# A change to a kernel

A Trainium2 kernel in raw Bass. Each change is traced through the code before it is run; then its result is given, and at the end why.

## The inputs

From the reference program:

~~~python
kernel_name = 'mk_gnn_ffn_d1_gnn_r8_d13a0a'
~~~

The reference program's inputs, by name, type and shape:

~~~text
x: float32 [6250, 256]
src: int32 [206250]
dst: int32 [206250]
edge_type_8: int32 [206250]
node_type_5: int32 [6250]
L0_gnn_basis0: float32 [4, 256, 256]
L0_gnn_comp0: float32 [8, 4]
L0_gnn_root0: float32 [256, 256]
L0_gnn_bias0: float32 [256]
L0_gnn_basis1: float32 [4, 256, 256]
L0_gnn_comp1: float32 [8, 4]
L0_gnn_root1: float32 [256, 256]
L0_gnn_bias1: float32 [256]
L0_gnn_lin_w: float32 [5, 256, 256]
L0_gnn_lin_b: float32 [5, 256]
L0_ffn_gamma: float32 [256]
L0_ffn_beta: float32 [256]
L0_ffn_Wr: float32 [256, 8]
L0_ffn_br: float32 [8]
L0_ffn_W1: float32 [8, 256, 512]
L0_ffn_b1: float32 [8, 512]
L0_ffn_W2: float32 [8, 512, 256]
L0_ffn_b2: float32 [8, 256]
~~~

## The kernel

This version passes the check below. Parts that the changes do not touch are left out, as marked.

~~~python
from contextlib import ExitStack
import math
import concourse.bass as bass
from concourse import mybir
ALU = mybir.AluOpType
ACT = mybir.ActivationFunctionType
AX = mybir.AxisListType
F32 = mybir.dt.float32
BF16 = mybir.dt.bfloat16
I32 = mybir.dt.int32
U32 = mybir.dt.uint32
P = 128
N, D, E, R, NBASIS, TYPES = 6250, 256, 206250, 8, 4, 5
EXPERTS, HID = 8, 512
EPS = 1e-5
HALVES = D // P
HCH = HID // P
BD = 64
SLOTS = BD * R
BLOCKS = -(-N // BD)
PAIRS = -(-N // P)
NPAD = PAIRS * P
LAST = N - (PAIRS - 1) * P
MEAN = E / N
START = 1
RUN = 3
TILES = 18
CAP = TILES * P
EROWS, ECOLS = 125, E // 125
EWINDOWS = E // CAP + 2
PADLEN, PADROWS = EWINDOWS * CAP - E, 6
PADKEY = float(BLOCKS * SLOTS)
GROUP = 7
GROUPS = PAIRS // GROUP
PARTS = 3
MROWS = BLOCKS * SLOTS + 2 * P
MCOLS = D + 1
def tile_windows():
    out = []
    for k in range(TILES):
        a, b = P * k / MEAN, (P * k + P - 1) / MEAN
        spread = 4.5 * math.sqrt(MEAN - 1) / MEAN
        out.append((max(0, math.floor(a - spread * math.sqrt(a) - 0.5)),
                    min(BD, math.ceil(b + spread * math.sqrt(b) + 0.5) + 1)))
    return out
WIN = tile_windows()
HOT_AT = [R * sum(hi - lo for lo, hi in WIN[:k]) for k in range(TILES + 1)]
HOT_MAX = R * max(hi - lo for lo, hi in WIN)
class Chain:
    def __init__(self, eng, sem):
        self.eng, self.sem, self.base, self.n = eng, sem, 0, 0
    def begin(self, base):
        self.base, self.n = base, 0
    def link(self, ins):
        self.n += 1
        ins.then_inc(self.sem, 1)
        self.eng.wait_ge(self.sem, self.base + self.n)
def build(nc, x, src, dst, etype, ntype, basis0, comp0, root0, bias0, basis1, comp1, root1, bias1,
          lin_w, lin_b, gamma, beta, Wr, br, W1, b1, W2, b2, out):
    with ExitStack() as ctx:
        def sb(name, shape, dt):
            return ctx.enter_context(nc.sbuf_tensor(name, shape, dt))
        def sem(name):
            return ctx.enter_context(nc.semaphore(name))
        def dram(name, shape, dt):
            return nc.dram_tensor(name, shape, dt, kind="Internal").ap()
        key_d = dram("key_d", (EWINDOWS * CAP,), F32)
        src_d = dram("src_d", (EWINDOWS * CAP,), F32)
        table = [dram("table0", (NPAD, PARTS * D), BF16), dram("table1", (NPAD, PARTS * D), BF16)]
        idx_d = dram("idx_d", (P, BLOCKS, TILES), I32)
        rel_d = dram("rel_d", (P, BLOCKS, TILES), F32)
        inv_d = dram("inv_d", (BLOCKS, SLOTS), F32)
        featT = sb("featT", [P, HALVES, NPAD], F32)
        slot = sb("slot", [P, TILES, PARTS * D], BF16)
        wrel = sb("wrel", [P, R, HALVES, D], F32)
        scaled = sb("scaled", [P, HALVES, R, P], F32)
        basis = scaled[:, :, :, :].rearrange("p a r n -> p (a r n)").rearrange(
            "p (b k e) -> p b k e", b=NBASIS, k=HALVES)
        ffn_w = sb("ffn_w", [P, HALVES * EXPERTS * HID + EXPERTS * HCH * D], F32)
        w1_sb = ffn_w[:, 0:HALVES * EXPERTS * HID].rearrange("p (e k h) -> p e k h", e=EXPERTS, k=HALVES)
        w2_sb = ffn_w[:, HALVES * EXPERTS * HID:].rearrange("p (e c d) -> p e c d", e=EXPERTS, c=HCH)
        linw_sb = sb("linw_sb", [P, TYPES, HALVES, D], F32)
        root_sb = sb("root_sb", [P, HALVES, D], F32)
        wr_sb = sb("wr_sb", [P, HALVES, EXPERTS], F32)
# ... lines 85 to 92 left out
        ident = sb("ident", [P, P], F32)
        ones_b = sb("ones_b", [P, P], BF16)
        ones_f = sb("ones_f", [P, P], F32)
# ... lines 96 to 115 left out
        idle = sb("idle", [P, 1], F32)
# ... lines 117 to 126 left out
        o = sb("o", [P, D], F32)
        def carve(t, at, n):
            return t[:, at:at + n]
        GW = GROUP * D
        xg = [carve(ffn_w, i * GW, GW).rearrange("p (t d) -> p t d", t=GROUP) for i in range(2)]
# ... lines 132 to 141 left out
        early = slot[:, :, :].rearrange("p t d -> p (t d)").bitcast(F32)
# ... lines 143 to 149 left out
        rel_all = hot[:, :, :].rearrange("p a c -> p (a c)").bitcast(F32)[:, 0:BLOCKS * TILES].rearrange(
            "p (b t) -> p b t", t=TILES)
        padt = [inv[0:PADROWS, :, :].rearrange("p a c -> p (a c)")[:, 0:PADLEN // PADROWS],
                act[0:PADROWS, :, :, :].rearrange("p a c n -> p (a c n)")[:, 0:PADLEN // PADROWS]]
        limit_col = sb("limit_col", [P, 1], F32)
        limit_row = x1[:, 0:BLOCKS]
        before = x1[:, P:P + BLOCKS]
        found = sb("found", [P, 4], F32)
        row_i = sb("row_i", [P, 1], I32)
        start_i = sb("start_i", [P, 1], I32)
        bank = [ctx.enter_context(nc.psum_tensor(f"bank{i}", [P, 512], F32)) for i in range(8)]
        S = bank[0:2]
        T, T2, C = bank[2], bank[3], bank[4]
        HP = bank[4:6]
        YP = bank[6:8]
        raw_in = [sem(f"raw_in{i}") for i in range(3)]
        s_const = sem("s_const")
        weights_in = sem("weights_in")
        basis_in = [sem(f"basis_in{i}") for i in range(2)]
        ffn_in = sem("ffn_in")
# ... lines 170 to 172 left out
        s_count = sem("s_count")
        row_ready = sem("row_ready")
        rows_in = sem("rows_in")
        start_ready = sem("start_ready")
        win_in = sem("win_in")
        win_rel = sem("win_rel")
        win_T = sem("win_T")
        win_copied = sem("win_copied")
        tables_ready = sem("tables_ready")
        tables_out = sem("tables_out")
        pool_waited = sem("pool_waited")
        s_dve = sem("s_dve")
        s_wrel = sem("s_wrel")
        xg_in = [sem(f"xg_in{i}") for i in range(2)]
        g_stat = sem("g_stat")
        g_norm = sem("g_norm")
        g_var = sem("g_var")
        g_std = sem("g_std")
        ln_var = sem("ln_var")
        ln_std = sem("ln_std")
        margin_done = sem("margin_done")
# ... lines 194 to 200 left out
        g_out = [sem(f"g_out{i}") for i in range(2)]
        idx_in = [sem(f"idx_in{i}") for i in range(2)]
        gathered = [sem(f"gathered{k}") for k in range(TILES)]
        used = {k: sem(f"used{k}") for k in range(RUN - 1, TILES, RUN)}
        hot_ready = sem("hot_ready")
        sc_ready = sem("sc_ready")
# ... lines 207 to 214 left out
        parts_out = sem("parts_out")
# ... lines 216 to 228 left out
        wfT_done = sem("wfT_done")
        h_ps = sem("h_ps")
        h_act = sem("h_act")
        y_ps = sem("y_ps")
        y_acc = sem("y_acc")
        b2_ps = sem("b2_ps")
        o_done = sem("o_done")
        out_done = sem("out_done")
        N_WEIGHTS = 12
        def summed(eng, G, h, back=0):
            eng.wait_ge(used[TILES - 1], G * 2 + (START + h + 1 - back))
        block = ctx.enter_context(nc.Block())
        x_g = x[0:(GROUPS - 1) * GROUP * P, :].rearrange("(g t p) d -> g p t d", t=GROUP, p=P)
        tab_g = table[0].rearrange("(g t p) d -> g p t d", t=GROUP, p=P)
        tab_p = table[1].rearrange("(g p) d -> g p d", p=P)
        inv_p = inv_d.rearrange("(g a) s -> g a s", a=2)
        @block.sync
        def _(sp):
            for q in (relu_done, rest_done, o_done, mid_done, lo_done, znT_done, lin_acc, *used.values()):
                sp.sem_inc(q, START)
            for i, a in enumerate((dst, etype, src)):
                sp.dma_start(raw[:, i, :], a.rearrange("(p c) -> p c", p=EROWS)).then_inc(raw_in[i], 16)
            def load_group(i, g):
                if not isinstance(g, int) or g >= 2:
                    sp.wait_ge(g_norm, g - 1)
                if isinstance(g, int) and g == GROUPS - 1:
                    base = g * GROUP * P
                    sp.dma_start(xg[i][:, 0:GROUP - 1, :], x[base:base + (GROUP - 1) * P, :].rearrange(
                        "(t p) d -> p t d", p=P)).then_inc(xg_in[i], 16)
                    sp.dma_start(xg[i][0:LAST, GROUP - 1, :], x[N - LAST:N, :]).then_inc(xg_in[i], 16)
                else:
                    src_ap = x_g[g] if isinstance(g, int) else x_g[bass.ds(g, 1), :, :, :].rearrange(
                        "a p t d -> (a p) t d")
                    sp.dma_start(xg[i], src_ap).then_inc(xg_in[i], 16)
            load_group(0, 0)
            load_group(1, 1)
# ... lines 265 to 284 left out
            def store_group(i, g):
                sp.wait_ge(g_hi, g + 1)
                sp.wait_ge(g_mid, g + 1)
                sp.wait_ge(g_lo, g + 1)
                dst_ap = tab_g[g] if isinstance(g, int) else tab_g[bass.ds(g, 1), :, :, :].rearrange(
                    "a p t d -> (a p) t d")
                sp.dma_start(dst_ap, gparts[i].rearrange("p t q d -> p t (q d)")).then_inc(g_out[i], 16)
            with sp.Fori(0, (GROUPS - 1) // 2 - 1) as g2:
                for i in range(2):
                    store_group(i, g2 * 2 + i)
                    load_group(i, g2 * 2 + i + 2)
            store_group(0, GROUPS - 3)
            load_group(0, GROUPS - 1)
            store_group(1, GROUPS - 2)
            store_group(0, GROUPS - 1)
            sp.wait_ge(tables_ready, 1)
            sp.dma_start(idx_d, idx_all[:, :, :]).then_inc(tables_out, 16)
            sp.dma_start(rel_d, rel_all).then_inc(tables_out, 16)
            sp.wait_ge(tables_out, 32)
            def load_edges(h, G, p):
                summed(sp, G, h, back=2)
                b = p * 2 + h
                cut = bass.ds(b, 1)
                sp.dma_start(idx[:, h, :], idx_d[:, cut, :].rearrange("p a t -> p (a t)")).then_inc(idx_in[h], 16)
                sp.dma_start(rel[:, h, :], rel_d[:, cut, :].rearrange("p a t -> p (a t)")).then_inc(idx_in[h], 16)
            def store_inv(p):
                sp.wait_ge(sc_ready, p * 2 + 2)
                sp.dma_start(inv_p[bass.ds(p, 1), :, :], inv[0:1, :, :]).then_inc(inv_out, 16)
            for h in range(2):
                load_edges(h, 0, 0)
            with sp.Fori(1, PAIRS) as p:
                for h in range(2):
                    load_edges(h, p, p)
                store_inv(p - 1)
            store_inv(PAIRS - 1)
            for i in range(2):
                sp.wait_ge(g_out[i], 16 * (4 - i))
            sp.wait_ge(g_Tc, GROUPS)
            sp.dma_start(w1_sb.rearrange("p e k h -> p (e k) h"),
# ... lines 324 to 332 left out
            def load_inv(h, G, p):
                sp.wait_ge(sc_ready, (G * 2 + h) - 1)
                sp.dma_start(inv[:, h, :], inv_p[bass.ds(p, 1), h, :].rearrange(
                    "a s -> (a s)").partition_broadcast(P)).then_inc(inv_in[h], 16)
            def load_nodes(p, n=P):
                sp.wait_ge(lin_acc, START + 6 * p)
                at = bass.ds(p * P, n)
                sp.dma_start(xcur[0:n, :], x[at, :]).then_inc(node_in, 16)
                sp.dma_start(ntcol[0:n, :], ntype[at].rearrange("(p a) -> p a", a=1)).then_inc(node_in, 16)
                sp.dma_start(ntrow[:, 0:n], ntype[at].partition_broadcast(TYPES)).then_inc(node_in, 16)
            for h in range(2):
                load_edges(h, PAIRS, 0)
                load_inv(h, PAIRS, 0)
            with sp.Fori(1, PAIRS) as p:
                for h in range(2):
                    load_edges(h, p + PAIRS, p)
                    load_inv(h, p + PAIRS, p)
                load_nodes(p - 1)
            load_nodes(PAIRS - 1, LAST)
            sp.wait_ge(out_done, 16 * PAIRS)
        @block.gpsimd
        def _(gp):
            def plain():
                gp.sem_inc(pool_waited, 1)
            gp.memset(padt[0], PADKEY)
            gp.memset(padt[1], 0.0).then_inc(s_const, 1)
# ... lines 359 to 369 left out
            gp.iota(pid[:, :], [[0, 1]], base=0, channel_multiplier=1, allow_small_or_imprecise_dtypes=True)
            gp.memset(ident[:, :], 0.0).then_inc(s_const, 1)
            gp.wait_ge(s_const, 2)
            gp.affine_select(out=ident[:, :], in_=ident[:, :], compare_op=ALU.not_equal, fill=1.0, base=0,
                             pattern=[[-1, P]], channel_multiplier=1).then_inc(s_const, 1)
            gp.wait_ge(row_ready, 1)
            gp.wait_ge(edges_out, 64)
            gp.indirect_dma_start(out=rows, out_offset=None, in_=key_d[0:E].rearrange("(p c) -> p c", c=ECOLS),
                                  in_offset=bass.IndirectOffsetOnAxis(ap=row_i[0:BLOCKS, 0:1], axis=0)).then_inc(rows_in, 16)
            gp.wait_ge(start_ready, 1)
            for i, a in enumerate((key_d, src_d)):
                gp.indirect_dma_start(out=win[:, i, :], out_offset=None,
                                      in_=a.rearrange("(p c) -> p c", c=CAP),
                                      in_offset=bass.IndirectOffsetOnAxis(ap=start_i[0:BLOCKS, 0:1], axis=1)).then_inc(win_in, 16)
            def mid(i, g):
                gp.wait_ge(g_rest, g + 1)
                gp.wait_ge(g_out[i], 16 * ((g - i) // 2) if isinstance(g, int) else 8 * (g - i))
                gp.tensor_copy(gparts[i][:, :, 1, :], grest).then_inc(g_mid, 1)
            mid(0, 0)
            mid(1, 1)
            with gp.Fori(1, (GROUPS - 1) // 2) as g2:
                for i in range(2):
                    gp.wait_ge(g_rest, g2 * 2 + i + 1)
                    gp.wait_ge(g_out[i], g2 * 16)
                    plain()
                    gp.tensor_copy(gparts[i][:, :, 1, :], grest).then_inc(g_mid, 1)
            mid(0, GROUPS - 1)
            def gathers(layer, G):
                blocks = [gp.snap(G * 2 + (START + h)) for h in range(2)]
                for h in range(2):
                    n = blocks[h]
                    gp.wait_ge(idx_in[h], G * 32 + 32)
                    for k in range(TILES):
                        if k % RUN == 0:
                            gp.wait_ge(used[k + RUN - 1], n)
                            plain()
                        gp.indirect_dma_start(out=slot[:, k, :], out_offset=None, in_=table[layer],
                                              in_offset=bass.IndirectOffsetOnAxis(ap=idx[:, h, k:k + 1], axis=0)).then_inc(gathered[k], 16)
            for i in range(2):
                gp.wait_ge(g_out[i], 16 * (4 - i))
            with gp.Fori(0, PAIRS) as p:
                gathers(0, p)
            gp.wait_ge(parts_out, 16 * PAIRS)
            with gp.Fori(PAIRS, 2 * PAIRS) as p:
                gathers(1, p)
        @block.scalar
        def _(act_):
            sc = nc.scalar
            def norm_group(i, g):
                act_.wait_ge(g_var, g + 1)
                sc.activation(gvar[:, :], gvar[:, :], ACT.Sqrt, bias=eps_col[:, :]).then_inc(g_std, 1)
                act_.wait_ge(g_stat, g + 1)
                if not isinstance(g, int) or g >= 2:
                    act_.wait_ge(g_Tc, g - 1)
# ... lines 424 to 429 left out
                if not isinstance(g, int) or g >= 2:
                    act_.wait_ge(g_out[i], 8 * (g - i))
                sc.activation(gparts[i][:, :, 0, :], xn[i], ACT.Copy).then_inc(g_hi, 1)
                for j in range(4):
# ... lines 434 to 446 left out
            act_.wait_ge(weights_in, 16 * N_WEIGHTS)
            def relu(layer, G, p):
                act_.wait_ge(tr_done, G + 1)
                if layer == 0:
                    act_.wait_ge(hT_done, p)
                    act_.wait_ge(feat_saved, p)
                for k in range(HALVES):
                    last = sc.activation(hcur[:, k, :], T[:, k * P:(k + 1) * P], ACT.Relu,
                                         bias=bias_sb[layer][:, k:k + 1])
                last.then_inc(relu_done, 1)
            def publish(p):
                act_.wait_ge(hT_done, p + 1)
                act_.wait_ge(parts_out, p * 16)
                sc.activation(parts[:, 0, :], T2[:, 0:D], ACT.Copy).then_inc(hi_done, 1)
                act_.wait_ge(rest_done, START + p + 1)
                sc.activation(parts[:, 1, :], rest[:, :], ACT.Copy).then_inc(mid_done, 1)
                act_.wait_ge(lo_done, START + p + 1)
                act_.wait_ge(mid_done, START + p + 1)
                act_.dma_start(tab_p[bass.ds(p, 1), :, :].rearrange("a p d -> (a p) d"),
                               parts[:, :, :].rearrange("p q d -> p (q d)")).then_inc(parts_out, 16)
            relu(0, 0, 0)
            publish(0)
# ... lines 469 to 471 left out
            def dense(p, n=P):
# ... lines 473 to 484 left out
                for e in range(EXPERTS):
# ... lines 486 to 492 left out
                    if e == 4:
                        act_.wait_ge(wfT_ps, p + 1)
                        sc.activation(wfT[:, :], T2[0:EXPERTS, 256:256 + P], ACT.Copy).then_inc(wfT_done, 1)
                act_.wait_ge(o_done, START + p + 1)
                act_.dma_start(out[bass.ds(p * P, n), :], o[0:n, :]).then_inc(out_done, 16)
            dense(0)
            with act_.Fori(1, PAIRS - 1) as p:
                dense(p)
            dense(PAIRS - 1, LAST)
            act_.wait_ge(out_done, 16 * PAIRS)
        @block.vector
        def _(dve):
            v = nc.vector
            ch = Chain(dve, s_dve)
            def plain():
                v.memset(idle[:, :], 0.0)
            dve.wait_ge(s_const, 3)
            for i in range(3):
                dve.wait_ge(raw_in[i], 16)
            v.scalar_tensor_tensor(out=edge_f[:, 0, :], in0=raw[:, 0, :], scalar=float(R), in1=raw[:, 1, :],
                                   op0=ALU.mult, op1=ALU.add).then_inc(edges_f, 1)
            v.tensor_copy(edge_f[:, 1, :], raw[:, 2, :]).then_inc(edges_f, 1)
            dve.wait_ge(edges_f, 2)
            v.tensor_scalar(before[0:EROWS, :], limit_row[0:EROWS, :], edge_f[:, 0, 0:1], None,
                            ALU.is_gt).then_inc(s_before, 1)
            dve.wait_ge(s_count, 1)
            B = slice(0, BLOCKS)
            ch.link(v.tensor_scalar(found[B, 0:1], T[B, 0:1], -1.0, 0.0, ALU.add, ALU.max))
            v.tensor_copy(row_i[B, :], found[B, 0:1]).then_inc(row_ready, 1)
            dve.wait_ge(rows_in, 16)
            ch.link(v.tensor_scalar(rows, rows, limit_col[B, 0:1], None, ALU.is_lt))
            ch.link(v.tensor_reduce(found[B, 1:2], rows, AX.X, ALU.add))
            ch.link(v.scalar_tensor_tensor(out=found[B, 2:3], in0=found[B, 0:1], scalar=float(ECOLS),
                                           in1=found[B, 1:2], op0=ALU.mult, op1=ALU.add))
            v.tensor_copy(start_i[B, :], found[B, 2:3]).then_inc(start_ready, 1)
            def group(i, g):
                dve.wait_ge(xg_in[i], 8 * (g - i) + 16 + (16 if isinstance(g, int) and g == GROUPS - 1 else 0))
# ... lines 530 to 541 left out
                v.scalar_tensor_tensor(out=gshift[:, i, :], in0=gmv[:, :, 0], scalar=-1.0,
                                       in1=grstd[:, i, :], op0=ALU.mult, op1=ALU.mult).then_inc(g_stat, 1)
                dve.wait_ge(g_hi, g + 1)
                dve.wait_ge(g_mid, g)
                dve.wait_ge(g_lo, g)
                v.tensor_tensor(grest, xn[i], gparts[i][:, :, 0, :], ALU.subtract).then_inc(g_rest, 1)
                dve.wait_ge(g_mid, g + 1)
                v.tensor_tensor(gparts[i][:, :, 2, :], grest, gparts[i][:, :, 1, :],
                                ALU.subtract).then_inc(g_lo, 1)
            GL = 3
            ch0 = ch.n
# ... lines 553 to 562 left out
            v.tensor_scalar(win[:, 0, :], win[:, 0, :], limit_col[B, 0:1], None,
                            ALU.subtract).then_inc(win_rel, 1)
            for j in range(TILES // 2):
                dve.wait_ge(win_T, j + 1)
                for a in range(2):
                    k = 2 * j + a
                    pb = bank[4 + j % 2][:, a * 256:a * 256 + BLOCKS]
                    pi = bank[4 + j % 2][:, a * 256 + P:a * 256 + P + BLOCKS]
                    v.tensor_scalar(rel_all[:, :, k], pb, float(-R * WIN[k][0]), None, ALU.add)
                    last = v.tensor_copy(idx_all[:, :, k], pi)
                last.then_inc(win_copied, 1)
            dve.wait_ge(win_copied, TILES // 2)
            v.memset(found[:, 3:4], 0.0).then_inc(tables_ready, 1)
            def relations(layer):
                dve.wait_ge(basis_in[layer], 16 * (layer + 1))
                for b in range(NBASIS):
                    for r in range(R):
                        s = comp_sb[layer][:, r * NBASIS + b:r * NBASIS + b + 1]
                        if b == 0:
                            last = v.tensor_scalar(wrel[:, r, :, :], basis[:, b, :, :], s, None, ALU.mult)
                        else:
                            last = v.scalar_tensor_tensor(out=wrel[:, r, :, :], in0=basis[:, b, :, :], scalar=s,
                                                          in1=wrel[:, r, :, :], op0=ALU.mult, op1=ALU.add)
                    ch.link(last) if b < NBASIS - 1 else last.then_inc(s_wrel, 1)
            def one_hots(h, G):
                dve.wait_ge(idx_in[h], G * 32 + 32)
                summed(dve, G, h, back=2)
                for k in range(TILES):
                    w = HOT_AT[k + 1] - HOT_AT[k]
                    last = v.tensor_scalar(hot[:, h, HOT_AT[k]:HOT_AT[k + 1]], iota_b[:, 0:w],
                                           rel[:, h, k:k + 1], None, ALU.is_equal)
                last.then_inc(hot_ready, 1)
            def scale(layer, h, G, p):
                summed(dve, G, h)
                iv = inv[:, h, :]
# ... lines 598 to 604 left out
                for k in range(HALVES):
                    last = v.tensor_tensor(
                        scaled[:, k, :, h * BD:(h + 1) * BD].rearrange("p r n -> p n r"),
                        S[k][:, :].rearrange("p (n r) -> p n r", r=R),
                        iv.rearrange("p (n r) -> p n r", r=R), ALU.mult)
                last.then_inc(sc_ready, 1)
            def save(p):
                dve.wait_ge(relu_done, START + p + 1)
                v.tensor_copy(featT[:, :, bass.ds(p * P, P)], hcur[:, :, :]).then_inc(feat_saved, 1)
                dve.wait_ge(hi_done, p + 1)
                dve.wait_ge(mid_done, START + p)
                dve.wait_ge(lo_done, START + p)
                v.tensor_tensor(rest[:, :], T2[:, 0:D], parts[:, 0, :], ALU.subtract).then_inc(rest_done, 1)
                dve.wait_ge(mid_done, START + p + 1)
                v.tensor_tensor(parts[:, 2, :], rest[:, :], parts[:, 1, :], ALU.subtract).then_inc(lo_done, 1)
            def layer_norm(dst_, src_, count):
                plain()
                ch.link(v.bn_stats(stats[:, :], src_))
                plain()
                v.bn_aggr(mv[:, :], stats[:, :]).then_inc(ln_var, 1)
                dve.wait_ge(ln_std, count)
                ch.link(v.reciprocal(rstd[:, :], std[:, :]))
                return v.tensor_scalar(dst_, src_, mv[:, 0:1], rstd[:, 0:1], ALU.subtract, ALU.mult)
            def typed(p):
                dve.wait_ge(node_in, p * 48 + 48)
                v.tensor_scalar(tmask[:, :], iota8[:, 0:TYPES], ntcol[:, 0:1], None, ALU.is_equal)
                v.tensor_scalar(tmaskT[:, :], ntrow[:, :], pid[0:TYPES, 0:1], None,
                                ALU.is_equal).then_inc(mask_done, 1)
                dve.wait_ge(mask_done, p + 1)
                dve.wait_ge(o_done, START + p)
                for j in range(TYPES + 1):
# ... lines 636 to 638 left out
                    v.scalar_tensor_tensor(out=x1[:, :], in0=YP[j % 2][:, 0:D], scalar=s, in1=acc[:, :],
                                           op0=ALU.mult, op1=ALU.add).then_inc(lin_acc, 1)
                    dve.wait_ge(lin_acc, START + p * 6 + j + 1)
                dve.wait_ge(znT_done, START + p)
                ch.link(layer_norm(zn[:, :], x1[:, :], p * 2 + 1))
                layer_norm(zn[:, :], zn[:, :], p * 2 + 2).then_inc(zn_done, 1)
            def route(p):
# ... lines 646 to 652 left out
                v.tensor_copy(topf[:, :], topi[:, 0:2])
                v.tensor_tensor(soft[:, 0:1], top[:, 0:1], top[:, 1:2], ALU.subtract).then_inc(margin_done, 1)
                dve.wait_ge(tanh_done, p + 1)
                v.tensor_scalar(soft[:, 2:3], soft[:, 1:2], 0.5, 0.5, ALU.mult, ALU.add)
                ch.link(v.tensor_scalar(soft[:, 3:4], soft[:, 1:2], -0.5, 0.5, ALU.mult, ALU.add))
                v.tensor_scalar(wfull[:, 0, :], iota8[:, :], topf[:, 0:1], soft[:, 2:3], ALU.is_equal, ALU.mult)
                ch.link(v.tensor_scalar(wfull[:, 1, :], iota8[:, :], topf[:, 1:2], soft[:, 3:4],
                                        ALU.is_equal, ALU.mult))
                v.tensor_tensor(wfull[:, 0, :], wfull[:, 0, :], wfull[:, 1, :], ALU.add).then_inc(wf_done, 1)
                dve.wait_ge(wf_done, p + 1)
            def mix(p):
                for e in range(EXPERTS):
                    dve.wait_ge(y_ps, p * EXPERTS + e + 1)
                    acc = x1 if e == 0 else o
                    v.scalar_tensor_tensor(out=o[:, :], in0=YP[e % 2][:, 0:D], scalar=wfull[:, 0, e:e + 1],
                                           in1=acc[:, :], op0=ALU.mult, op1=ALU.add).then_inc(y_acc, 1)
                    dve.wait_ge(y_acc, p * EXPERTS + e + 1)
                dve.wait_ge(b2_ps, p + 1)
                v.tensor_tensor(o[:, :], o[:, :], T[:, 0:D], ALU.add).then_inc(o_done, 1)
            def layer_steps(layer):
                g0 = layer * PAIRS
                one_hots(0, g0)
                one_hots(1, g0)
                scale(layer, 0, g0, 0)
                one_hots(0, g0 + 1)
                scale(layer, 1, g0, 0)
                one_hots(1, g0 + 1)
                base = ch.base + ch.n
                def body(p, more=True):
                    G = p + g0
                    scale(layer, 0, G, p)
                    if more:
                        one_hots(0, G + 1)
                    if layer == 0:
                        scale(layer, 1, G, p)
                        if more:
                            one_hots(1, G + 1)
                        save(p - 1)
                    else:
                        typed(p - 1)
                        scale(layer, 1, G, p)
                        if more:
                            one_hots(1, G + 1)
                        route(p - 1)
                        mix(p - 1)
                per = 4 if layer == 0 else 5 + 4
                with dve.Fori(1, PAIRS - 1) as p:
                    ch.begin(p * per + (base - per))
                    body(p)
                    assert ch.n == per, ch.n
                ch.begin(base + per * (PAIRS - 2))
                body(PAIRS - 1, more=False)
                if layer == 0:
                    save(PAIRS - 1)
                else:
                    typed(PAIRS - 1)
                    route(PAIRS - 1)
                    mix(PAIRS - 1)
            dve.wait_ge(weights_in, 16 * N_WEIGHTS)
            dve.wait_ge(tables_out, 32)
            relations(0)
            layer_steps(0)
            relations(1)
            layer_steps(1)
        @block.tensor
        def _(pe):
            t = nc.tensor
            pe.wait_ge(s_const, 3)
            pe.wait_ge(s_before, 1)
            t.matmul(T[0:BLOCKS, 0:1], before[0:EROWS, :], ones_f[0:EROWS, 0:1], start=True,
                     stop=True).then_inc(s_count, 1)
            def turn_group(i, g):
                pe.wait_ge(g_norm, g + 1)
                pe.wait_ge(g_Tc, g)
                for j in range(4):
                    n = min(4, 2 * GROUP - 4 * j) // 2
                    for k in range(HALVES):
                        for a in range(n):
                            last = t.transpose(bank[j][:, (k * n + a) * P:(k * n + a + 1) * P],
                                               xn[i][:, 2 * j + a, k * P:(k + 1) * P], ident[:, :])
                    last.then_inc(g_T, 1)
# ... lines 734 to 741 left out
            for j in range(TILES // 2):
                if j >= 2:
                    pe.wait_ge(win_copied, j - 1)
                for a in range(2):
                    k = 2 * j + a
                    t.transpose(bank[4 + j % 2][:, a * 256:a * 256 + BLOCKS], win[:, 0, k * P:(k + 1) * P],
                                ident[0:BLOCKS, 0:BLOCKS])
                    last = t.transpose(bank[4 + j % 2][:, a * 256 + P:a * 256 + P + BLOCKS],
                                       win[:, 1, k * P:(k + 1) * P], ident[0:BLOCKS, 0:BLOCKS])
                last.then_inc(win_T, 1)
            pe.wait_ge(win_copied, TILES // 2)
            def aggregate(layer, h, G):
                pe.wait_ge(hot_ready, G * 2 + h + 1)
                pe.wait_ge(sc_ready, G * 2 + h)
                full = pe.snap(G * 32 + (h * 16 + 16)) if not isinstance(G, int) else G * 32 + h * 16 + 16
                for k in range(TILES):
                    lo, hi = WIN[k]
                    oh = hot[:, h, HOT_AT[k]:HOT_AT[k + 1]]
                    pe.wait_ge(gathered[k], full)
                    if layer == 0:
                        t.matmul(C[:, R * lo:R * hi], ones_b[:, :], oh, start=(k == 0), stop=(k == TILES - 1),
                                 skip_group_check=True)
                    for f in range(HALVES):
                        for q in range(PARTS):
                            last = t.matmul(S[f][:, R * lo:R * hi],
                                            slot[:, k, q * D + f * P:q * D + (f + 1) * P], oh,
                                            start=(k == 0 and q == 0), stop=(k == TILES - 1 and q == PARTS - 1),
                                            skip_group_check=True)
                    if k % RUN == RUN - 1:
                        last.then_inc(used[k], 1)
            def transform(layer, G, p):
                pe.wait_ge(sc_ready, G * 2 + 2)
                if layer == 0:
                    pe.wait_ge(relu_done, START + p)
                else:
                    pe.wait_ge(o_done, START + p)
                for o_ in range(HALVES):
                    n = 0
                    for k in range(HALVES):
                        t.matmul(T[:, o_ * P:(o_ + 1) * P], root_sb[:, k, o_ * P:(o_ + 1) * P],
                                 featT[:, k, bass.ds(p * P, P)], start=(k == 0), stop=False)
                        for r in range(R):
                            n += 1
                            last = t.matmul(T[:, o_ * P:(o_ + 1) * P], wrel[:, r, k, o_ * P:(o_ + 1) * P],
                                            scaled[:, k, r, :], start=False, stop=(n == R * HALVES))
                last.then_inc(tr_done, 1)
            def turn(p):
                pe.wait_ge(relu_done, START + p + 1)
                pe.wait_ge(rest_done, START + p)
                for k in range(HALVES):
                    last = t.transpose(T2[:, k * P:(k + 1) * P], hcur[:, k, :], ident[:, :])
                last.then_inc(hT_done, 1)
            def typed(p):
                pe.wait_ge(relu_done, START + p + (PAIRS + 1))
                pe.wait_ge(mask_done, p + 1)
                for j in range(TYPES + 1):
                    if j >= 2:
                        pe.wait_ge(lin_acc, START + p * 6 + (j - 1))
                    Y = YP[j % 2][:, 0:D]
# ... lines 801 to 806 left out
            def experts(p):
# ... lines 808 to 812 left out
                for k in range(HALVES):
                    t.matmul(T[:, 0:EXPERTS], xnT[:, k, :], wr_sb[:, k, :], start=(k == 0), stop=False)
                t.matmul(T[:, 0:EXPERTS], ones_f[0:1, :], br_sb[:, :], start=False, stop=True).then_inc(lg_done, 1)
                def up(e):
                    if e >= 2:
                        pe.wait_ge(h_act, p * EXPERTS + (e - 1))
                    for c in range(HCH):
                        for k in range(HALVES):
                            last = t.matmul(HP[e % 2][:, c * P:(c + 1) * P], w1_sb[:, e, k, c * P:(c + 1) * P],
                                            xnT[:, k, :], start=(k == 0), stop=(k == HALVES - 1))
                    last.then_inc(h_ps, 1)
                def down(e):
                    pe.wait_ge(h_act, p * EXPERTS + (e + 1))
                    if e >= 2:
                        pe.wait_ge(y_acc, p * EXPERTS + (e - 1))
                    else:
                        pe.wait_ge(lin_acc, START + p * 6 + 6)
                    for c in range(HCH):
                        last = t.matmul(YP[e % 2][:, 0:D], act[:, e % 2, c, :], w2_sb[:, e, c, :],
                                        start=(c == 0), stop=(c == HCH - 1))
                    last.then_inc(y_ps, 1)
                up(0)
                up(1)
                for e in range(EXPERTS):
                    down(e)
                    if e + 2 < EXPERTS:
                        up(e + 2)
                    if e == 1:
                        pe.wait_ge(wf_done, p + 1)
                        t.transpose(T2[0:EXPERTS, 256:256 + P], wfull[:, 0, :], ident[:, :]).then_inc(wfT_ps, 1)
                    if e == 5:
                        pe.wait_ge(wfT_done, p + 1)
                        t.matmul(T[:, 0:D], wfT[:, :], b2_sb[:, :], start=True, stop=True).then_inc(b2_ps, 1)
            pe.wait_ge(g_Tc, GROUPS)
            pe.wait_ge(weights_in, 16 * N_WEIGHTS)
            aggregate(0, 0, 0)
            aggregate(0, 1, 0)
            pe.wait_ge(s_wrel, 1)
            with pe.Fori(1, PAIRS) as p:
                aggregate(0, 0, p)
                transform(0, p - 1, p - 1)
                aggregate(0, 1, p)
                turn(p - 1)
            transform(0, PAIRS - 1, PAIRS - 1)
            turn(PAIRS - 1)
            aggregate(1, 0, PAIRS)
            aggregate(1, 1, PAIRS)
            pe.wait_ge(s_wrel, 2)
            pe.wait_ge(basis_in[1], 32)
            pe.wait_ge(ffn_in, 48)
            pe.wait_ge(feat_saved, PAIRS)
            with pe.Fori(1, PAIRS) as p:
                aggregate(1, 0, p + PAIRS)
                transform(1, p + (PAIRS - 1), p - 1)
                typed(p - 1)
# ... lines 868 to 872 left out
_INS = ['x', 'src', 'dst', 'edge_type_8', 'node_type_5', 'L0_gnn_basis0', 'L0_gnn_comp0', 'L0_gnn_root0',
# ... lines 874 to 876 left out
def kernel(**inputs):
# ... lines 878 to 883 left out
    for name in _INS:
        a = _np.ascontiguousarray(inputs[name])
        arrays[f"in_{name}_dram"] = a
        args.append(nc.dram_tensor(f"in_{name}_dram", a.shape, _mybir.dt.from_np(a.dtype), kind="ExternalInput").ap())
    args.append(nc.dram_tensor("out_0_dram", (N, D), _mybir.dt.float32, kind="ExternalOutput").ap())
# ... lines 889 to 892 left out
~~~

## The check

Each version is built for the chip and then run in the instruction-level simulator with its race detector on. The run must end, and the outputs must be finite and agree with the reference within bounds. A version can fail by a data race, a semaphore race, a deadlock, NaN or inf, wrong values, a read of memory that it has not written, or a refusal by the build. The simulator fills memory that was never written with NaN and refuses most reads of bytes that still belong to an earlier tile.

## Change 1, to the kernel above

~~~diff
--- before.py
+++ after.py
@@ -33,7 +33,10 @@
 GROUP = 7
 GROUPS = PAIRS // GROUP
 PARTS = 3
-MROWS = BLOCKS * SLOTS + 2 * P
+MROWS = (BLOCKS + 1) * SLOTS
+SPARE = BLOCKS * SLOTS + P
+STEPS = -(-E // P)
+QUADS = SLOTS // P
 MCOLS = D + 1
 def tile_windows():
     out = []
@@ -70,6 +73,7 @@
         idx_d = dram("idx_d", (P, BLOCKS, TILES), I32)
         rel_d = dram("rel_d", (P, BLOCKS, TILES), F32)
         inv_d = dram("inv_d", (BLOCKS, SLOTS), F32)
+        sums_d = dram("sums_d", (MROWS, MCOLS), F32)
         featT = sb("featT", [P, HALVES, NPAD], F32)
         slot = sb("slot", [P, TILES, PARTS * D], BF16)
         wrel = sb("wrel", [P, R, HALVES, D], F32)
@@ -157,6 +161,22 @@
         found = sb("found", [P, 4], F32)
         row_i = sb("row_i", [P, 1], I32)
         start_i = sb("start_i", [P, 1], I32)
+        MW = QUADS * MCOLS
+        sums_sb = [carve(early, i * MW, MW).rearrange("p (q c) -> p q c", q=QUADS) for i in range(2)]
+        zeros = carve(early, 2 * MW, MW)
+        g_rows = carve(early, 3 * MW, PARTS * D // 2).bitcast(BF16)
+        g_sum = carve(early, 3 * MW + 384, MCOLS)
+        same = carve(early, 3 * MW + 648, P // 2).bitcast(BF16)
+        below = carve(early, 3 * MW + 712, P)
+        before_me = carve(early, 3 * MW + 840, P)
+        g_key = carve(early, 3 * MW + 968, 1)
+        g_srcf = carve(early, 3 * MW + 969, 1)
+        g_src = carve(early, 3 * MW + 970, 1).bitcast(I32)
+        g_dest = carve(early, 3 * MW + 971, 1).bitcast(I32)
+        g_tmp = carve(early, 3 * MW + 972, 3)
+        spare_row = carve(early, 3 * MW + 975, 1)
+        in_window = xg[0].rearrange("p t d -> p (t d)")[:, 0:BLOCKS * TILES].rearrange("p (b t) -> p b t", t=TILES)
+        general_i = sb("general_i", [1, 1], I32)
         bank = [ctx.enter_context(nc.psum_tensor(f"bank{i}", [P, 512], F32)) for i in range(8)]
         S = bank[0:2]
         T, T2, C = bank[2], bank[3], bank[4]
@@ -179,8 +199,11 @@
         win_T = sem("win_T")
         win_copied = sem("win_copied")
         tables_ready = sem("tables_ready")
+        same_ready = sem("same_ready")
+        s_general = sem("s_general")
         tables_out = sem("tables_out")
         pool_waited = sem("pool_waited")
+        sp_waited = sem("sp_waited")
         s_dve = sem("s_dve")
         s_wrel = sem("s_wrel")
         xg_in = [sem(f"xg_in{i}") for i in range(2)]
@@ -235,8 +258,26 @@
         o_done = sem("o_done")
         out_done = sem("out_done")
         N_WEIGHTS = 12
+        matched = sem("matched")
+        matched_sum = sem("matched_sum")
+        general_known = sem("general_known")
+        zeros_made = sem("zeros_made")
+        below_made = sem("below_made")
+        sums_cleared = sem("sums_cleared")
+        edge_in = sem("edge_in")
+        edge_idx = sem("edge_idx")
+        key_row = sem("key_row")
+        dest_ready = sem("dest_ready")
+        edge_rows = sem("edge_rows")
+        edge_sum = sem("edge_sum")
+        edge_sum_out = sem("edge_sum_out")
+        added = sem("added")
+        sums_in = [sem(f"sums_in{i}") for i in range(2)]
         def summed(eng, G, h, back=0):
             eng.wait_ge(used[TILES - 1], G * 2 + (START + h + 1 - back))
+        def is_general(eng):
+            eng.wait_ge(general_known, 1)
+            return eng.value_load(general_i[0:1, 0:1], min_val=0, max_val=1)
         block = ctx.enter_context(nc.Block())
         x_g = x[0:(GROUPS - 1) * GROUP * P, :].rearrange("(g t p) d -> g p t d", t=GROUP, p=P)
         tab_g = table[0].rearrange("(g t p) d -> g p t d", t=GROUP, p=P)
@@ -301,15 +342,42 @@
             sp.dma_start(idx_d, idx_all[:, :, :]).then_inc(tables_out, 16)
             sp.dma_start(rel_d, rel_all).then_inc(tables_out, 16)
             sp.wait_ge(tables_out, 32)
+            general = is_general(sp)
+            def plain():
+                sp.sem_inc(sp_waited, 1)
             def load_edges(h, G, p):
                 summed(sp, G, h, back=2)
+                plain()
                 b = p * 2 + h
+                with sp.If(general):
+                    sp.dma_start(sums_sb[h], sums_d[bass.ds(b * SLOTS, SLOTS), :].rearrange(
+                        "(q p) c -> p q c", p=P)).then_inc(sums_in[h], 16)
+                with sp.Else():
+                    load_tables(h, b)
+            def general_sums(layer):
+                sp.wait_ge(zeros_made, layer + 1)
+                with sp.Fori(layer * (BLOCKS + 1), (layer + 1) * (BLOCKS + 1)) as b:
+                    at = b - layer * (BLOCKS + 1)
+                    sp.dma_start(sums_d[bass.ds(at * SLOTS, SLOTS), :].rearrange("(p q) c -> p (q c)", p=P),
+                                 zeros).then_inc(sums_cleared, 16)
+                    sp.wait_ge(sums_cleared, b * 16 + 16)
+                    plain()
+                with sp.Fori(0, STEPS) as i:
+                    for v, a in ((g_key, key_d), (g_srcf, src_d)):
+                        sp.dma_start(v, a[bass.ds(i * P, P)].rearrange("(p a) -> p a", a=1)).then_inc(edge_in, 16)
+                    sp.wait_ge(added, i * 16 + (layer * STEPS * 16 + 16))
+                    plain()
+            def load_tables(h, b):
                 cut = bass.ds(b, 1)
                 sp.dma_start(idx[:, h, :], idx_d[:, cut, :].rearrange("p a t -> p (a t)")).then_inc(idx_in[h], 16)
                 sp.dma_start(rel[:, h, :], rel_d[:, cut, :].rearrange("p a t -> p (a t)")).then_inc(idx_in[h], 16)
             def store_inv(p):
                 sp.wait_ge(sc_ready, p * 2 + 2)
                 sp.dma_start(inv_p[bass.ds(p, 1), :, :], inv[0:1, :, :]).then_inc(inv_out, 16)
+            with sp.If(general):
+                for i in range(2):
+                    sp.wait_ge(g_out[i], 16 * (4 - i))
+                general_sums(0)
             for h in range(2):
                 load_edges(h, 0, 0)
             with sp.Fori(1, PAIRS) as p:
@@ -340,6 +408,9 @@
                 sp.dma_start(xcur[0:n, :], x[at, :]).then_inc(node_in, 16)
                 sp.dma_start(ntcol[0:n, :], ntype[at].rearrange("(p a) -> p a", a=1)).then_inc(node_in, 16)
                 sp.dma_start(ntrow[:, 0:n], ntype[at].partition_broadcast(TYPES)).then_inc(node_in, 16)
+            with sp.If(general):
+                sp.wait_ge(parts_out, 16 * PAIRS)
+                general_sums(1)
             for h in range(2):
                 load_edges(h, PAIRS, 0)
                 load_inv(h, PAIRS, 0)
@@ -405,13 +476,41 @@
                             plain()
                         gp.indirect_dma_start(out=slot[:, k, :], out_offset=None, in_=table[layer],
                                               in_offset=bass.IndirectOffsetOnAxis(ap=idx[:, h, k:k + 1], axis=0)).then_inc(gathered[k], 16)
+            def general_sums(layer):
+                gp.memset(zeros, 0.0)
+                gp.memset(below, 0.0).then_inc(zeros_made, 1)
+                gp.wait_ge(zeros_made, layer + 1)
+                gp.iota(spare_row, [[0, 1]], base=SPARE, channel_multiplier=1,
+                        allow_small_or_imprecise_dtypes=True)
+                gp.affine_select(out=below, in_=below, compare_op=ALU.is_ge, fill=1.0, base=0,
+                                 pattern=[[1, P]], channel_multiplier=-1).then_inc(below_made, 1)
+                with gp.Fori(0, STEPS) as i:
+                    n = i + layer * STEPS
+                    gp.wait_ge(edge_idx, n + 1)
+                    plain()
+                    gp.indirect_dma_start(out=g_rows, out_offset=None, in_=table[layer],
+                                          in_offset=bass.IndirectOffsetOnAxis(ap=g_src, axis=0)).then_inc(edge_rows, 16)
+                    gp.wait_ge(dest_ready, n + 1)
+                    plain()
+                    gp.wait_ge(edge_sum_out, n + 1)
+                    plain()
+                    gp.indirect_dma_start(out=sums_d, out_offset=bass.IndirectOffsetOnAxis(ap=g_dest, axis=0),
+                                          in_=g_sum, in_offset=None, compute_op=ALU.add).then_inc(added, 16)
+                    gp.wait_ge(added, n * 16 + 16)
+                    plain()
             for i in range(2):
                 gp.wait_ge(g_out[i], 16 * (4 - i))
-            with gp.Fori(0, PAIRS) as p:
-                gathers(0, p)
-            gp.wait_ge(parts_out, 16 * PAIRS)
-            with gp.Fori(PAIRS, 2 * PAIRS) as p:
-                gathers(1, p)
+            general = is_general(gp)
+            with gp.If(general):
+                general_sums(0)
+                gp.wait_ge(parts_out, 16 * PAIRS)
+                general_sums(1)
+            with gp.Else():
+                with gp.Fori(0, PAIRS) as p:
+                    gathers(0, p)
+                gp.wait_ge(parts_out, 16 * PAIRS)
+                with gp.Fori(PAIRS, 2 * PAIRS) as p:
+                    gathers(1, p)
         @block.scalar
         def _(act_):
             sc = nc.scalar
@@ -504,6 +603,7 @@
         def _(dve):
             v = nc.vector
             ch = Chain(dve, s_dve)
+            chg = Chain(dve, s_general)
             def plain():
                 v.memset(idle[:, :], 0.0)
             dve.wait_ge(s_const, 3)
@@ -572,7 +672,37 @@
                     last = v.tensor_copy(idx_all[:, :, k], pi)
                 last.then_inc(win_copied, 1)
             dve.wait_ge(win_copied, TILES // 2)
-            v.memset(found[:, 3:4], 0.0).then_inc(tables_ready, 1)
+            ch.begin(ch.base + ch.n)
+            ch.link(v.tensor_scalar(in_window, rel_all, 0.0, None, ALU.is_ge))
+            for k in range(TILES):
+                last = v.scalar_tensor_tensor(out=in_window[:, :, k], in0=rel_all[:, :, k],
+                                              scalar=float(HOT_AT[k + 1] - HOT_AT[k]), in1=in_window[:, :, k],
+                                              op0=ALU.is_lt, op1=ALU.mult)
+            ch.link(last)
+            v.tensor_reduce(found[:, 3:4], in_window, AX.XY, ALU.add).then_inc(matched, 1)
+            dve.wait_ge(matched_sum, 1)
+            v.tensor_scalar(general_i[:, :], T[0:1, 1:2], float(E), None, ALU.is_lt).then_inc(general_known, 1)
+            v.memset(idle[:, :], 0.0).then_inc(tables_ready, 1)
+            general = is_general(dve)
+            def general_sums(layer):
+                dve.wait_ge(below_made, layer + 1)
+                with dve.Fori(0, STEPS) as i:
+                    n = i + layer * STEPS
+                    chg.begin(n * 3)
+                    dve.wait_ge(edge_in, n * 32 + 32)
+                    v.tensor_copy(g_src, g_srcf).then_inc(edge_idx, 1)
+                    dve.wait_ge(key_row, n + 1)
+                    chg.link(v.tensor_scalar(same, T[:, 0:P], g_key, None, ALU.is_equal))
+                    chg.link(v.tensor_tensor(before_me, same, below, ALU.mult))
+                    v.tensor_reduce(g_tmp[:, 0:1], before_me, AX.X, ALU.add).then_inc(same_ready, 1)
+                    dve.wait_ge(same_ready, n + 1)
+                    v.tensor_scalar(g_tmp[:, 1:2], g_tmp[:, 0:1], 0.5, None, ALU.is_lt)
+                    chg.link(v.tensor_tensor(g_tmp[:, 2:3], g_key, spare_row, ALU.subtract))
+                    v.scalar_tensor_tensor(out=g_dest, in0=g_tmp[:, 2:3], scalar=g_tmp[:, 1:2], in1=spare_row,
+                                           op0=ALU.mult, op1=ALU.add).then_inc(dest_ready, 1)
+                    dve.wait_ge(edge_sum, n + 1)
+                    v.tensor_copy(g_sum, T2[:, 0:MCOLS]).then_inc(edge_sum_out, 1)
+                    assert chg.n == 3
             def relations(layer):
                 dve.wait_ge(basis_in[layer], 16 * (layer + 1))
                 for b in range(NBASIS):
@@ -585,6 +715,11 @@
                                                           in1=wrel[:, r, :, :], op0=ALU.mult, op1=ALU.add)
                     ch.link(last) if b < NBASIS - 1 else last.then_inc(s_wrel, 1)
             def one_hots(h, G):
+                with dve.If(general):
+                    pass
+                with dve.Else():
+                    one_hots_fast(h, G)
+            def one_hots_fast(h, G):
                 dve.wait_ge(idx_in[h], G * 32 + 32)
                 summed(dve, G, h, back=2)
                 for k in range(TILES):
@@ -710,8 +845,12 @@
                     mix(PAIRS - 1)
             dve.wait_ge(weights_in, 16 * N_WEIGHTS)
             dve.wait_ge(tables_out, 32)
+            with dve.If(general):
+                general_sums(0)
             relations(0)
             layer_steps(0)
+            with dve.If(general):
+                general_sums(1)
             relations(1)
             layer_steps(1)
         @block.tensor
@@ -750,9 +889,38 @@
                                        win[:, 1, k * P:(k + 1) * P], ident[0:BLOCKS, 0:BLOCKS])
                 last.then_inc(win_T, 1)
             pe.wait_ge(win_copied, TILES // 2)
+            pe.wait_ge(matched, 1)
+            t.matmul(T[0:1, 1:2], found[:, 3:4], ones_f[:, 0:1], start=True, stop=True).then_inc(matched_sum, 1)
+            general = is_general(pe)
+            def general_sums(layer):
+                with pe.Fori(0, STEPS) as i:
+                    n = i + layer * STEPS
+                    pe.wait_ge(edge_in, n * 32 + 32)
+                    t.matmul(T[:, 0:P], g_key.broadcast_to([P, P]), ident[:, :], start=True,
+                             stop=True).then_inc(key_row, 1)
+                    pe.wait_ge(same_ready, n + 1)
+                    pe.wait_ge(edge_rows, n * 16 + 16)
+                    t.matmul(T2[:, D:MCOLS], same, ones_b[:, 0:1], start=True, stop=True)
+                    for q in range(PARTS):
+                        last = t.matmul(T2[:, 0:D], same, g_rows[:, q * D:(q + 1) * D], start=(q == 0),
+                                        stop=(q == PARTS - 1))
+                    last.then_inc(edge_sum, 1)
             def aggregate(layer, h, G):
+                pe.wait_ge(sc_ready, G * 2 + h)
+                with pe.If(general):
+                    pe.wait_ge(sums_in[h], G * 16 + 16)
+                    for q in range(QUADS):
+                        at = slice(q * P, (q + 1) * P)
+                        if layer == 0:
+                            t.matmul(C[:, at], sums_sb[h][:, q, D:MCOLS].broadcast_to([P, P]), ident[:, :],
+                                     start=True, stop=True)
+                        for f in range(HALVES):
+                            last = t.transpose(S[f][:, at], sums_sb[h][:, q, f * P:(f + 1) * P], ident[:, :])
+                    last.then_inc(used[TILES - 1], 1)
+                with pe.Else():
+                    aggregate_fast(layer, h, G)
+            def aggregate_fast(layer, h, G):
                 pe.wait_ge(hot_ready, G * 2 + h + 1)
-                pe.wait_ge(sc_ready, G * 2 + h)
                 full = pe.snap(G * 32 + (h * 16 + 16)) if not isinstance(G, int) else G * 32 + h * 16 + 16
                 for k in range(TILES):
                     lo, hi = WIN[k]
@@ -845,6 +1013,8 @@
                         t.matmul(T[:, 0:D], wfT[:, :], b2_sb[:, :], start=True, stop=True).then_inc(b2_ps, 1)
             pe.wait_ge(g_Tc, GROUPS)
             pe.wait_ge(weights_in, 16 * N_WEIGHTS)
+            with pe.If(general):
+                general_sums(0)
             aggregate(0, 0, 0)
             aggregate(0, 1, 0)
             pe.wait_ge(s_wrel, 1)
@@ -855,6 +1025,8 @@
                 turn(p - 1)
             transform(0, PAIRS - 1, PAIRS - 1)
             turn(PAIRS - 1)
+            with pe.If(general):
+                general_sums(1)
             aggregate(1, 0, PAIRS)
             aggregate(1, 1, PAIRS)
             pe.wait_ge(s_wrel, 2)
~~~

### Trace

1. The diff, in order.
- Constants: MROWS, SPARE, STEPS, QUADS.
- DRAM: sums_d. SBUF: views of `early`, in_window over xg[0], and a new [1,1] tensor general_i.
- New semaphores and `is_general`, which waits on general_known and loads a register.
- SP: load_edges splits on general; general_sums added.
- Pool: general_sums added; gathers move under Else.
- Vector: in_window, a reduce into found[:, 3:4], a read of T[0:1, 1:2], general_i, then tables_ready; general_sums; one_hots wrapped in If.
- Tensor: a matmul into T[0:1, 1:2] (bank 2), general_sums, and aggregate split with its sc_ready wait moved first.

2. Sizes. BLOCKS = 98, SLOTS = 512, TILES = 18, QUADS = 4, MW = 1028. The `early` view holds 18*768*2/4 = 6912 floats, and the last carve ends at 3084 + 976 = 4060. in_window needs 98*18 = 1764 of the 1792 floats in xg[0]. STEPS = 1612 and 1612*128 = 206336, inside 91*2304 = 209664. The highest spare row is 50176 + 128 + 127, below MROWS = 99*512 = 50688. All fit. general_i adds little SBUF, and the whole sum cannot be formed from the printed lines.

3. Which branch runs? `in_window` is 1 where rel >= 0 and rel is below the window width, and 0 otherwise. Windows end at or before slot 512 of their own block, so a neighbouring block's edge or a PADKEY edge is not counted. An edge inside its window counts once. The unmodified kernel gives right values through these same one-hot windows, so the sum on the drawn inputs should be 206250, exact in fp32. `is_lt` then gives 0 and the Else branches run. The general bodies must only build.

4. Is the arithmetic before the flag ordered on Vector? `ch.begin(ch.base + ch.n)` keeps the running total of s_dve. The is_ge op is linked, then 18 scalar_tensor_tensor ops run and the last is linked, then the reduce increments matched. Later links in relations(0) continue from base + 2. Every partition of rel_all was written, because `pb` spans all 128 rows, so found[:, 3:4] is fully written before Tensor reads it behind `pe.wait_ge(matched, 1)`. That closes.

5. Is xg[0] free for in_window? Vector waited on g_hi for group 6, and ACT issues that Copy of xn[0] within norm_group for that group; the normalising lines are left out (norm_group, partly). The later w1 load into ffn_w sits on SP behind `sp.wait_ge(tables_ready, 1)`, which follows the reduce through matched and matched_sum. No fault shown there.

6. Who else uses bank 2 when the new matmul writes it? `T = bank[2]`. turn_group transposes into `bank[j]` for j in 0..3, so bank 2 receives group data at j = 2: n = min(4, 14 - 8)//2 = 2, four transposes of 128 columns, all 512 columns. The new matmul `t.matmul(T[0:1, 1:2], found[:, 3:4], ...)` writes partition 0, column 1, inside that area. g_T counts each filled bank and g_Tc is what turn_group waits on before refilling, so g_Tc stands for the evacuation of the banks into featT. The evacuating lines inside norm_group's `for j in range(4)` are left out.

7. Does Tensor wait for group 6's evacuation before this matmul? In turn_group the waits are `pe.wait_ge(g_norm, g + 1)` and `pe.wait_ge(g_Tc, g)`. For g = 0 that is 0, for g = 3 it is 3, for g = 6 it is 6. So the last group's own copies, which bring g_Tc to 7, are not covered. Then come the window transposes into banks 4 and 5, which groups do not touch, gated on win_copied. The first printed wait for 7 is `pe.wait_ge(g_Tc, GROUPS)`, which stands after the definitions, below the new matmul. In the earlier kernel nothing on Tensor wrote banks 0 to 3 between those points, so that late wait covered the next use of T.

8. Could another path order it? The matmul waits on win_copied = 9 and matched = 1, both from Vector. Vector's printed wait on the ACT side for group 6 is `dve.wait_ge(g_hi, g + 1)`. ACT increments g_hi before its `for j in range(4)` loop over the transposed banks, so g_hi = 7 says nothing about the copies that follow. g_mid = 7 comes from Pool and depends on g_rest and g_out of earlier groups. win_T comes from Tensor itself. win_in comes from Pool's indirect DMAs, issued before the groups. None of these carries g_Tc = 7. Lines left out between turn_group and the window loop could hold a wait, but the printed late g_Tc wait would then be redundant.

9. In time, ACT's few copies will usually end while Vector does two subtractions and nine window rounds. The order is only by duration, not by any semaphore. The Trainium skill on PSUM says a TensorE write and a ScalarE or VectorE access to one bank and quadrant must be semaphore-guarded by bank and quadrant, since hardware neither arbitrates nor stalls. The access is also on the same bytes, so a happens-before detector has an overlapping pair.

10. Remaining places. Vector's read of T[0:1, 1:2] follows matched_sum, and Tensor's next write to T follows general_known through is_general. In the Else path, load_edges still waits used[17] at back=2 before overwriting idx and rel; aggregate_fast keeps hot_ready and gathered; sc_ready moves only earlier. one_hots_fast keeps its idx_in and used waits. tables_ready still follows every write of rel_all and idx_all. These hold.

11. Builder side: g_key.broadcast_to as a stationary operand with step 0, bf16 same against bf16 g_rows and ones_b, fp32 transposes of sums_sb, and an accumulating indirect DMA on Pool, where the Trainium skill places accumulation. T2[:, D:MCOLS] finishes before T2[:, 0:D] starts its group, so the cleared bits do no harm. No refusal follows from the lines.

12. Forecast: the fault met first would be the unordered pair in bank 2, the new count matmul into T[0:1, 1:2] against the evacuation of group 6's transposes, with g_Tc = 7 awaited only afterwards. The doubt is the hidden lines around turn_group and norm_group, which might order it. A data race is the likelier result.

Verdict before the run: it fails with a data race (chance of passing: 36 in 100).

### Result

The version failed with a data race.

~~~text
PsumBankConflict: PSUM bank conflict (core 0): PE WRITE(bank2) and the earlier Activation READ(bank2) both use PSUM bank 2, partitions 0-31, and nothing orders them: the earlier instruction is Activation instruction #117 and engine PE is only synchronized with Activation instructions through #111.
Prior Instruction I-1178 : ACT Activation out=[dt.float32@featT_set+12160:[[12544, 128], [1, 256]]] in=[dt.float32@bank2_set+256:[[512, 128], [1, 256]], 0, 1, 0] func=ActivationFunctionType.Copy 
Current Instruction I-2874 :  PE Matmult wait:S[matched]>=1 out=[dt.float32@bank2_set+1:[[512, 1], [1, 1]]] in=[dt.float32@ones_f_set:[[128, 128], [1, 1]], dt.float32@found_set+3:[[4, 128], [1, 1]]] start_tensor_calc=True stop_tensor_calc=True tile_size=(128, 32) tile_position=(0, 0)  update:S[matched_sum]++1
~~~

## Trying a fix

Step 7 found it. Activation #117 reads `bank2_set+256` into `featT_set+12160`, which is 6272 + 5888: half 1, j = 2 of group 6. PE reaches I-2874 synchronized only through #111. `pe.wait_ge(g_Tc, GROUPS)` is needed before this matmul.

~~~diff
--- before.py
+++ after.py
@@ -890,4 +890,5 @@
                 last.then_inc(win_T, 1)
             pe.wait_ge(win_copied, TILES // 2)
+            pe.wait_ge(g_Tc, GROUPS)
             pe.wait_ge(matched, 1)
             t.matmul(T[0:1, 1:2], found[:, 3:4], ones_f[:, 0:1], start=True, stop=True).then_inc(matched_sum, 1)
~~~

With g_Tc at 7, every group copy out of banks 0 to 3 precedes the write to T[0:1, 1:2]. The same wait already stands later, so the count is reachable, and group 6's copies likely need only transposes issued earlier, so no cycle appears. The risk is a second fault behind the first, in the flag loads, the new branches or the shared views. That risk is moderate, since steps 3 to 5 and 10 account for most of the executed path. Chance of passing: 77 in 100.

The patched version passed the check.

The run confirms that Tensor's wait for g_Tc = 7 orders the bank 2 pair and that the wait is reachable; the patched version was not run on a chip. The patch cures the fault and keeps the whole change. The count also covers group 6's copies out of banks 0, 1 and 3, which this matmul does not need ordered. That one g_Tc count covers all of a group's copies rests on left-out lines. The check asked for no other change; that says nothing of a branch that it did not run.

## Why change 1 failed

The rule, from the message and the PSUM page of the Trainium skill, is that two engines' accesses to one bank and 32-partition quadrant must be ordered, whatever columns they touch. Before the change the late g_Tc wait was enough, since no printed Tensor write reached banks 0 to 3 in between.

A chip is exposed too: the page reports PSUM_COLLISION and wrong read data when such accesses overlap in time. Whether they overlap here is not run.

The trace in hindsight. Steps 6 to 8 decided it. Step 9's "The access is also on the same bytes" is false for the reported pair: the write is column 1, the read columns 256 to 511. The half-0 copy of the same bank would cover column 1, likely also unordered, but the message does not name it.

Steps 6, 7 and 8 rested on left-out lines of norm_group and after turn_group; the message settles that no hidden wait orders the pair. Step 5 also leaned on norm_group. The patched version keeps in_window, the split branches and the builder forms of steps 4, 5, 10 and 11, so the check accepts them. The general branch's correctness stays open: the result does not show which branch ran.

To carry over. When a new matmul borrows a PSUM bank between two phases, find the earlier reads and writes that other engines make in the same bank and quadrant, and check that each is ordered before the matmul. A wait placed later in Tensor's stream does not help.
